# A change to a kernel

A Trainium2 kernel in raw Bass. Each change is traced through the code before it is run; then its result is given, and at the end why.

## The inputs

From the reference program:

~~~python
kernel_name = 'mk_lm_tower_d1_tok_ids768_r4_3c4454'
~~~

The reference program's inputs, by name, type and shape:

~~~text
x: int32 [2, 2048]
L0_tok_color_W: float32 [4, 64]
L0_tok_shape_W: float32 [4, 64]
L0_tok_quantity_W: float32 [4, 64]
L0_tok_special_W: float32 [6, 192]
L0_attn_norm1_w: float32 [192]
L0_attn_in_proj_w: float32 [192, 920]
L0_attn_conv_w: float32 [512, 4]
L0_attn_conv_b: float32 [512]
L0_attn_dt_bias: float32 [24]
L0_attn_A_log: float32 [24]
L0_attn_D: float32 [24]
L0_attn_out_proj_w: float32 [384, 192]
L0_attn_norm2_w: float32 [192]
L0_attn_w_gate: float32 [192, 768]
L0_attn_w_up: float32 [192, 768]
L0_attn_w_down: float32 [768, 192]
L0_ffn_gate_weight: float32 [8, 192]
L0_ffn_gate_bias: float32 [8]
L0_ffn_w1: float32 [8, 128, 192]
L0_ffn_w2: float32 [8, 192, 128]
L0_ffn_w3: float32 [8, 128, 192]
L0_ffn_sw1: float32 [128, 192]
L0_ffn_sw2: float32 [192, 128]
L0_ffn_sw3: float32 [128, 192]
~~~

## The kernel

This version passes the check below. Parts that the changes do not touch are left out, as marked.

~~~python
from contextlib import ExitStack
import concourse.bass as bass
from concourse import mybir
ALU = mybir.AluOpType
ACT = mybir.ActivationFunctionType
AX_X = mybir.AxisListType.X
F32 = mybir.dt.float32
F16 = mybir.dt.float16
BF16 = mybir.dt.bfloat16
I32 = mybir.dt.int32
NB = 2
L = 2048
Q = 128
NC = L // Q
D = 192
DH, DT = 128, D - 128
V = 70
DI = 384
NH, HD = 24, 16
NS = 64
KC = 4
NM = (DI + 2 * NS) // 128
DM = 768
NF = DM // 128
# ... lines 25 to 31 stand in the diff
COL_X = ZD
COL_G = COL_X + NM * 128
COL_U = COL_G + DM
COL_E = COL_U + DM
COL_R = COL_E + (NE + 1) * 2 * NI
COLS = COL_R + NE
HF = NH // 2
UNITS = ((0, 2, 4, 6), (1, 3, 5, 7), (8, 10, 9, 11), (12, 14, 13, 15), (16, 18, 20, 22), (17, 19, 21, 23))
assert sorted(h for unit in UNITS for h in unit) == list(range(NH)) and len(UNITS) == NQ
def unit_heads(q):
    heads = sorted(UNITS[q])
# ... lines 43 to 51 left out
def later(c):
    return not (isinstance(c, int) and c == 0)
# ... lines 54 to 63 left out
def program(nc, tokens, position, vocab_ids, table, weights, norms, conv_w, conv_b, shared_rows, d_skip, w_out, w_down,
            w2, identity, lower_ones, head_rows, pair_rows, spread_rows, out):
    with ExitStack() as ctx:
        def sb(name, shape, dt=F32):
            return ctx.enter_context(nc.sbuf_tensor(name, shape, dt))
        def sem(name):
            return ctx.enter_context(nc.semaphore(name))
# ... lines 71 to 81 left out
        cw_ = sb("cw_", [128, NM, KC])
        cb_ = sb("cb_", [128, NM])
        shared = sb("shared", [128, 2 * NH + NE + NE * NE + NG * NG])
        dtb, alog, gbias = shared[:, 0:NH], shared[:, NH:2 * NH], shared[:, 2 * NH:2 * NH + NE]
        at = 2 * NH + NE
        before8 = shared[:, at:at + NE * NE].rearrange("p (e f) -> p e f", e=NE)
        at += NE * NE
# ... lines 89 to 94 stand in the diff
        w2t = sb("w2t", [128, NE + 1, D])
        idf = sb("idf", [128, 128])
# ... lines 97 to 103 left out
        mhalf = sb("mhalf", [128, 2])
# ... lines 105 to 113 left out
        u_h = sb("u_h", [128, 2, NB * Q], F16)
        u_l = sb("u_l", [128, NB * Q], F16)
        h0 = sb("h0", [128, NB, D])
        xr = sb("xr", [128, NM, NB, KC - 1 + Q])
        warm = sb("warm", [128, 1])
        xa = sb("xa", [128, NM, NB, Q])
        xs = sb("xs", [128, NM, NB, Q])
        bc = sb("bc", [128, NB, Q])
        zs = sb("zs", [128, KT, NB, Q])
        dx = sb("dx", [128, NB, NH])
# ... lines 124 to 134 left out
        ends = sb("ends", [128, 2, NB, NH])
        eend, wend = ends[:, 0], ends[:, 1]
        ecx = sb("ecx", [128, KT, NB, Q])
        lj = sb("lj", [128, NB, 2, 128], F16)
        ri = sb("ri", [128, NB, 2, HF, Q], F16)
# ... lines 140 to 146 stand in the diff
        mr = sb("mr", [128, NER, HG, Q])
        t1 = sb("t1", [128, NB, KT, Q])
        state = sb("state", [128, NB, DI])
        y = sb("y", [128, NB, KT, Q])
# ... lines 151 to 171 left out
        sv = sb("sv", [128, NB, NE])
        gs = sb("gs", [128, NB, NG])
        g_gt = sb("g_gt", [128, NB, NG, NG])
        g_ge = sb("g_ge", [128, NB, NG, NG])
        g_rank = sb("g_rank", [128, NB, NG])
        g_on = sb("g_on", [128, NB, NG, GE])
        e_gt = sb("e_gt", [128, NB, NE, NE])
        e_ge = sb("e_ge", [128, NB, NE, NE])
# ... lines 180 to 195 left out
        bank = [ctx.enter_context(nc.psum_tensor(f"bank{i}", [128, 512], F32)) for i in range(8)]
        p_pair = bank[0:2]
        p_out = bank[2:4]
        p_misc, p_d0, p_d1, p_y = bank[4:8]
        p_d = (p_d0, p_d1)
        in_first, in_small, in_w, in_late = sem("in_first"), sem("in_small"), sem("in_w"), sem("in_late")
        setup_v, setup_a, setup_p = sem("setup_v"), sem("setup_a"), sem("setup_p")
# ... lines 203 to 209 left out
        pre_v, front_v, back_v, pre_p, front_p, back_p, back_a = (sem(n) for n in (
            "pre_v", "front_v", "back_v", "pre_p", "front_p", "back_p", "back_a"))
        h0_copied = sem("h0_copied")
        x_done = [sem(f"x_done{i}") for i in range(2)]
        z_done = [sem(f"z_done{i}") for i in range(2)]
        xr_ready = [sem(f"xr_ready{i}") for i in range(2)]
        dx_ready, dn_ready, de_ready, dl_ready, pab_ready = (sem(n) for n in (
            "dx_ready", "dn_ready", "de_ready", "dl_ready", "pab_ready"))
        am_ready = sem("am_ready")
        xa_ready, halo_kept, xs_ready, b_ready = (sem(n) for n in (
            "xa_ready", "halo_kept", "xs_ready", "b_ready"))
        cum_done, eend_ready = sem("cum_done"), sem("eend_ready")
        cumx_done = [sem(f"cumx_done{i}") for i in range(2)]
        ecx_ready = [sem(f"ecx_ready{i}") for i in range(2)]
        g_done, gm_ready, bt_ready = sem("g_done"), sem("gm_ready"), sem("bt_ready")
# ... lines 225 to 231 stand in the diff
        e_ready = sem("e_ready")
        m_ready = sem("m_ready")
        yq_done = sem("yq_done")
# ... lines 235 to 241 stand in the diff
        y_sum = [sem(f"y_sum{b}") for b in range(NB)]
        y_ready = [sem(f"y_ready{b}") for b in range(NB)]
        m_out, hm_ready, rm_ready, vn_ready, vt_done = (sem(n) for n in (
            "m_out", "hm_ready", "rm_ready", "vn_ready", "vt_done"))
        v_hi_ready, v_hi_tail, v_lo_ready, v_lo_tail = (sem(n) for n in (
            "v_hi_ready", "v_hi_tail", "v_lo_ready", "v_lo_tail"))
        gu_done, sg_ready, gt_ready = sem("gu_done"), sem("sg_ready"), sem("gt_ready")
        mlp_done, h1_ready, stat2_ready, r2_ready, xn_ready, xnt_done = (sem(n) for n in (
            "mlp_done", "h1_ready", "stat2_ready", "r2_ready", "xn_ready", "xnt_done"))
        x_hi_ready, x_hi_tail, x_lo_ready, x_lo_tail = (sem(n) for n in (
# ... lines 252 to 258 stand in the diff
        decay_p, xs_first, out_sum = sem("decay_p"), sem("xs_first"), sem("out_sum")
        tap_ready = [sem(f"tap_ready{i}") for i in range(2)]
# ... lines 261 to 274 left out
        def _(sp):
# ... lines 276 to 288 left out
            def load(c):
# ... lines 290 to 292 left out
                sp.dma_start(tok[:], tokens[:, bass.ds(c * Q, Q)].partition_broadcast(V)).then_inc(tokens_in, 16)
                if later(c):
                    sp.wait_ge(h0_ready, c)
                settle(sp)
                sp.dma_start(pos[:], position[bass.ds(c * Q, Q), :]).then_inc(position_in, 16)
            def sums_in_rows(c):
                if not later(c):
                    sp.wait_ge(setup_v, SETUP_V)
                sp.wait_ge(lj_ready, c + 1)
                settle(sp)
                sp.dma_start(sums.rearrange("b f r i -> r b f i"), lj[0:64]).then_inc(sums_out, 16)
                sp.wait_ge(sums_out, c * 16 + 16)
                settle(sp)
                if later(c):
                    sp.wait_ge(d_done, c * NR)
                settle(sp)
                for b in range(NB):
                    for f in range(2):
# ... lines 311 to 317 stand in the diff
                if later_chunk(p):
                    load(p)
# ... lines 320 to 325 left out
            sp.dma_start(ids[:], vocab_ids).then_inc(in_first, 16)
            sp.dma_start(tab[:], table).then_inc(in_first, 16)
            load(0)
            sp.dma_start(idf[:], identity).then_inc(in_first, 16)
# ... lines 330 to 332 left out
            sp.dma_start(w_raw[:, rest], weights[0:DH, rest]).then_inc(in_late, 16)
            sp.dma_start(wt_raw[0:DT, rest], weights[DH:D, rest]).then_inc(in_late, 16)
            sp.dma_start(wt_raw[DT:128, rest], weights[DH:D, rest]).then_inc(in_late, 16)
# ... lines 336 to 341 left out
        def _(pool):
# ... lines 343 to 365 left out
            def halo(c):
                pool.wait_ge(xa_ready, c + 1)
                settle(pool)
                pool.tensor_copy(xr[:, :, :, 0:KC - 1], xr[:, :, :, Q:Q + KC - 1]).then_inc(halo_kept, 1)
            def weighted_x(c, b):
# ... lines 371 to 375 left out
                pool.tensor_tensor(xw[:, b].rearrange("p (g o d) -> p g o d", o=2, d=HD), blocks,
                                   wend[:, b, :].rearrange("p (g o) -> p g o", o=2).unsqueeze(3)
                                   .to_broadcast([128, NH // 2, 2, HD]), ALU.mult).then_inc(xw_ready[b], 1)
            def decayed(c, b):
                pool.wait_ge(eend_ready, c + 1)
                pool.wait_ge(yi_done[b], c + 1)
                if later(c):
                    pool.wait_ge(s_ready[b], c)
# ... lines 384 to 392 stand in the diff
                pool.wait_ge(zs_ready[1], c + 1)
                pool.tensor_tensor(y[:, b], y[:, b], zs[:, :, b, :], ALU.mult).then_inc(y_ready[b], 1)
            def mixed(c):
                pool.wait_ge(back_a, c * 2 + 2)
                settle(pool)
                pool.tensor_scalar(vv[:], ss[:], 1.0 / D, 1e-6, ALU.mult, ALU.add).then_inc(back_p, 1)
                pool.wait_ge(back_p, c + 1)
                pool.tensor_tensor(rm[:], vv[:], mhalf[:], ALU.pow).then_inc(rm_ready, 1)
# ... lines 401 to 445 left out
            def norm2(b):
                rsqrt(b, stat2_ready, mv2[:, :, 1], 1.0, 1e-5, var2[:], r2[:], front_p, 1, 1, r2_ready)
# ... lines 448 to 474 left out
        def _(act):
            act.wait_ge(in_w, 64)
            act.activation(w_hi[:, 0:COL_G], w_raw[:, 0:COL_G], ACT.Copy, scale=nrm[:, 0:1]).then_inc(w_in_hi, 1)
# ... lines 478 to 483 stand in the diff
                    .then_inc(w_rest_hi, 1)
                act.activation(wt_hi[:, COL_G:COL_E], wt_raw[:, COL_G:COL_E], ACT.Copy, scale=nrm[:, 3:4])\
                    .then_inc(w_rest_hi, 1)
                act.copy(w_hi[:, COL_E:COLS], w_raw[:, COL_E:COLS]).then_inc(w_rest_hi, 1)
                act.copy(wt_hi[:, COL_E:COLS], wt_raw[:, COL_E:COLS]).then_inc(w_rest_hi, 1)
            def split(c, done, src, hi, taken, head, tail):
                act.wait_ge(done, c + 1)
                if later(c):
# ... lines 492 to 513 stand in the diff
                if later(c):
                    act.wait_ge(y_ready[1], c)
                act.activation(zs[:, t], (p_y, p_misc)[i][:, 0:(t.stop - t.start) * NB * Q]
                               .rearrange("p (k b t) -> p k b t", b=NB, t=Q), ACT.Silu).then_inc(zs_ready[i], 1)
            def convolved_first(c):
# ... lines 519 to 525 stand in the diff
                if later(c):
# ... lines 527 to 542 stand in the diff
                    act.wait_ge(dl_ready, c)
# ... lines 544 to 547 left out
                act.activation(dl[:], de[:], ACT.Ln, bias=1.0).then_inc(dl_ready, 1)
# ... lines 549 to 554 left out
            def operands(c):
                act.wait_ge(cum_done, c + 1)
                if later(c):
                    act.wait_ge(d_done, c * NR)
# ... lines 559 to 562 left out
            def decays(c):
# ... lines 564 to 567 left out
                act.activation(ends[:], p_misc[:, 256:256 + 2 * NB * NH].rearrange("p (k b h) -> p k b h", k=2, b=NB),
                               ACT.Exp, scale=-1.0).then_inc(eend_ready, 1)
                for i, t in ((0, slice(0, 2)), (1, slice(2, KT))):
                    act.wait_ge(cumx_done[i], c + 1)
                    if later(c):
                        act.wait_ge(t1_ready[1], c)
# ... lines 574 to 576 left out
            def scan(c, b, between):
                for q in range(NQ):
                    if q in between:
                        between[q]()
                    r = b * NQ + q
                    act.wait_ge(d_done, c * NR + r + 1)
                    if later(c) or r - NER + 1 > 0:
# ... lines 584 to 595 stand in the diff
            def mixed_norm(c):
                act.wait_ge(rm_ready, c + 1)
                if later(c):
                    act.wait_ge(vt_done, c)
                for b in range(NB):
                    ins = act.activation(vn[:, b, :], p_out[0][:, b * D:(b + 1) * D], ACT.Copy, scale=rm[:, b:b + 1])
                ins.then_inc(vn_ready, 1)
            def swiglu(c, p):
                for f in range(NF):
                    act.wait_ge(gu_done, c * NF + f + 1)
                    if f >= 2:
                        act.wait_ge(gt_ready, c * NF + f - 1)
                    else:
                        if later(c):
                            act.wait_ge(hh_ready, c * NX)
                    act.activation(sg[:, f % 2, :], p_pair[f % 2][:, 0:NB * Q], ACT.Silu).then_inc(sg_ready, 1)
# ... lines 612 to 621 left out
            def weigh(c, e):
# ... lines 623 to 625 left out
                elif later(c):
                    act.wait_ge(acc_done, c * NP)
                p = p_out[(e + 1) % 2]
                if e == 0:
                    act.copy(wt_out[:, 0], p[:, 0:NB * D].rearrange("p (b d) -> p b d", b=NB)).then_inc(weighed, 1)
# ... lines 631 to 633 left out
                for b in range(NB):
                    ins = act.activation(wt_out[:, e % NWT, b], p[:, b * D:(b + 1) * D], ACT.Copy,
                                         scale=cw[:, b, e - 1:e])
                ins.then_inc(weighed, 1)
            def experts(c, p):
                for e in range(NX):
                    act.wait_ge(h13_done, c * NX + e + 1)
                    if e >= 2:
                        act.wait_ge(hh_ready, c * NX + e - 1)
                    else:
                        act.wait_ge(gt_ready, c * NF + NF - 1 + e)
# ... lines 645 to 651 stand in the diff
                            gates(p, 1)
# ... lines 653 to 663 left out
            def split_v(b):
                split(b, vt_done, p_out[1], v_h, (gu_done, NF), v_hi_ready, v_hi_tail)
            def split_x(b):
# ... lines 667 to 681 stand in the diff
                    if f is not None:
                        setup_rest()
                    pre_split(p)
                if f is not None:
                    scan(f, 1, {})
                if b is not None:
# ... lines 688 to 698 stand in the diff
                    softplus(p)
# ... lines 700 to 705 left out
        def _(ve):
            pre_steps, front_steps, back_steps = Steps(PRE_V), Steps(FRONT_V), Steps(BACK_V)
            setup_steps = Steps(0)
            def setup_table():
                ve.wait_ge(in_first, 48)
# ... lines 711 to 800 left out
            def convolve_tap(c, m, k):
                if m == 0 and k == 1:
                    front_steps.start()
                if k == 1:
                    ve.wait_ge(tap_ready[m // 2], c + 1)
                else:
                    ve.wait_ge(front_v, front_steps.reached(c))
                last = m == NM - 1 and k == KC - 1
                ve.scalar_tensor_tensor(xa[:, m], xr[:, m, :, k:k + Q], cw_[:, m, k:k + 1], xa[:, m], ALU.mult, ALU.add)\
                    .then_inc(xa_ready if last else front_v, 1)
                if not last:
                    front_steps.next(c)
                else:
                    assert front_steps.n == FRONT_V, front_steps.n
            def steps_dt(c):
# ... lines 816 to 822 stand in the diff
                ve.tensor_scalar(am_[:], dx[:], 0.0, None, ALU.max).then_inc(am_ready, 1)
            def masked_g(c):
                ve.wait_ge(bt_ready, c + 1)
                ve.tensor_tensor(gm[:], p_y[:, 0:NB * Q].rearrange("p (b i) -> p b i", b=NB),
                                 upper[:].unsqueeze(1).to_broadcast([128, NB, Q]), ALU.mult).then_inc(gm_ready, 1)
            def operands(c):
                ve.wait_ge(lj_high, c + 1)
                if later(c):
                    ve.wait_ge(d_done, c * NR)
# ... lines 832 to 846 left out
            def scan(c, b, between):
                for q in range(NQ):
                    r = b * NQ + q
                    ve.wait_ge(e_ready, c * NR + r + 1)
                    if q == 0:
                        ve.wait_ge(gm_ready, c + 1)
                    if later(c) or r - NER + 1 > 0:
                        ve.wait_ge(yq_done, c * NR + r - NER + 1)
                    ve.scalar_tensor_tensor(mr[:, r % NER], er[:, r % NER], 1.0,
                                            gm[:, b, :].unsqueeze(1).to_broadcast([128, HG, Q]), ALU.min, ALU.mult)\
                        .then_inc(m_ready, 1)
                    if q in between:
                        between[q]()
                    if q == (2, 5)[b]:
                        ve.wait_ge(yi_done[b], c + 1)
                        ve.wait_ge(ecx_ready[0], c + 1)
                        ve.wait_ge(ecx_ready[1], c + 1)
                        if later(c):
                            ve.wait_ge(y_sum[b], c)
# ... lines 866 to 875 stand in the diff
                ve.wait_ge(sn_done[b], c + 1)
                ve.wait_ge(s_decayed[b], c + 1)
                ve.tensor_tensor(state[NS:128, b, :], state[NS:128, b, :], p_misc[NS:128, 0:DI], ALU.add).then_inc(s_ready[b], 1)
            def mixed(c):
                ve.wait_ge(vn_ready, c + 1)
                ve.wait_ge(h0_copied, c + 1)
                if later(c):
                    ve.wait_ge(h1_ready, c)
                ve.tensor_tensor(hm[:], p_out[0][:, 0:NB * D].rearrange("p (b d) -> p b d", b=NB), h0[:], ALU.add)\
                    .then_inc(hm_ready, 1)
            def swiglu(c, p):
                for t in range(NF):
                    ve.wait_ge(sg_ready, c * NF + t + 1)
# ... lines 889 to 891 left out
                    ve.tensor_tensor(gt[:, t, :], sg[:, t % 2, :], p_pair[t % 2][:, NB * Q:2 * NB * Q], ALU.mult)\
                        .then_inc(gt_ready, 1)
# ... lines 894 to 918 left out
            def norm2(c):
                second_input(c)
                norm2_stats(c)
            def norm2_apply(c):
                ve.wait_ge(r2_ready, c + 1)
                if later(c):
                    ve.wait_ge(xnt_done, c)
                for b in range(NB):
                    ins = ve.tensor_scalar(xn[:, b, :], h1[:, b, :], mv2[:, b, 0:1], r2[:, b:b + 1], ALU.subtract, ALU.mult)
                ins.then_inc(xn_ready, 1)
            def ranks(c, s, n, before, gt_, ge_, p, m):
                other = s.unsqueeze(2).to_broadcast([128, NB, n, n])
                own = s.unsqueeze(3).to_broadcast([128, NB, n, n])
                prior = before.unsqueeze(1).to_broadcast([128, NB, n, n])
                ve.tensor_tensor(ge_[:], other, own, ALU.is_ge).then_inc(back_v, 1)
                back_steps.next(c)
                if p is not None:
                    convolve_tap(p, m, 1)
                ve.wait_ge(back_v, back_steps.reached(c))
                ve.tensor_tensor(ge_[:], ge_[:], prior, ALU.mult).then_inc(back_v, 1)
                ve.tensor_tensor(gt_[:], other, own, ALU.is_gt).then_inc(back_v, 1)
                back_steps.next(c)
                back_steps.next(c)
                if p is not None:
                    convolve_tap(p, m, 2)
                ve.wait_ge(back_v, back_steps.reached(c))
                ve.tensor_tensor(gt_[:], gt_[:], ge_[:], ALU.max).then_inc(back_v, 1)
                back_steps.next(c)
                if p is not None:
                    convolve_tap(p, m, 3)
                ve.wait_ge(back_v, back_steps.reached(c))
            def route_scores(c):
                ve.wait_ge(th_ready, c + 1)
                ve.tensor_scalar(sc[:], th[:], 0.5, 0.5, ALU.mult, ALU.add).then_inc(back_v, 1)
                ve.wait_ge(back_v, back_steps.next(c))
                ve.tensor_tensor(sv[:], sc[:], gbias.unsqueeze(1).to_broadcast([128, NB, NE]), ALU.add).then_inc(back_v, 1)
                ve.wait_ge(back_v, back_steps.next(c))
                pairs = sv[:].rearrange("p b (g j) -> p b g j", j=GE)
# ... lines 957 to 970 stand in the diff
                ve.tensor_tensor(g_sc[:], on, sc[:], ALU.mult).then_inc(back_v, 1)
# ... lines 972 to 974 left out
                ve.reduce_sum(e_rank[:], e_gt[:], AX_X).then_inc(back_v, 1)
# ... lines 976 to 981 left out
                ve.tensor_scalar(e_sum1[:], e_sum[:], 1e-6, None, ALU.add).then_inc(back_v, 1)
# ... lines 983 to 986 left out
                ve.tensor_tensor(cw[:], e_w[:], e_inv[:].unsqueeze(2).to_broadcast([128, NB, NE]), ALU.mult)\
                    .then_inc(cw_ready, 1)
# ... lines 989 to 994 stand in the diff
                    else:
                        if later(c):
                            ve.wait_ge(ex_done, c * NX)
                    ve.tensor_tensor(hh[:, e % NHH, :], sg[:, e % 2, :], p_pair[e % 2][:, NB * Q:2 * NB * Q], ALU.mult)\
# ... lines 999 to 1006 left out
                    if p is not None:
                        if e == 3:
                            for k in range(1, KC):
                                convolve_tap(p, NM - 1, k)
                        if e == 4:
                            operands(p)
                        if e == 6:
                            scaled_x(p, 0)
# ... lines 1015 to 1028 stand in the diff
                ins.then_inc(out_sum, 1)
            def split_v(b):
                split(b, v_hi_ready, v_hi_tail, p_out[1], v_h, v_l, v_lo_ready, v_lo_tail)
            def split_x(b):
                split(b, x_hi_ready, x_hi_tail, p_out[1], x_h, x_l, x_lo_ready, x_lo_tail)
            def body(p, f, b):
# ... lines 1035 to 1051 left out
                else:
                    pre_norm(p)
                    pre_apply(p)
# ... lines 1055 to 1063 stand in the diff
                    norm2_apply(b)
                if b is not None:
# ... lines 1066 to 1069 left out
                if not later(p):
                    setup_exponents(0)
# ... lines 1072 to 1087 stand in the diff
                        setup_exponents(1)
                    else:
# ... lines 1090 to 1099 left out
        def _(pe):
            def split_products(out_, cols, hi, lo, toks, weights_first):
                parts = ((w_hi[:, cols], hi[:, 0, toks]), (wt_hi[:, cols], hi[:, 1, toks]), (w_hi[:, cols], lo[:, toks]),
                         (w_lo[:, cols], hi[:, 0, toks]), (wt_lo[:, cols], hi[:, 1, toks]))
                for i, (w, x) in enumerate(parts):
                    a, b = (w, x) if weights_first else (x, w)
                    ins = pe.matmul(out_, a, b, start=(i == 0), stop=(i == len(parts) - 1))
                return ins
# ... lines 1108 to 1128 left out
            def project_dt(c, b):
                if not later(c):
                    pe.wait_ge(w_in_hi, 2)
                    pe.wait_ge(w_in_lo, 2)
                pe.wait_ge(u_hi_ready, c + 1)
                pe.wait_ge(u_hi_tail, c + 1)
                pe.wait_ge(u_lo_ready, c + 1)
                pe.wait_ge(u_lo_tail, c + 1)
# ... lines 1137 to 1146 stand in the diff
                pe.wait_ge(u_hi_ready, c + 1)
                pe.wait_ge(u_hi_tail, c + 1)
                pe.wait_ge(u_lo_ready, c + 1)
                pe.wait_ge(u_lo_tail, c + 1)
                if later(c):
                    pe.wait_ge(e_ready, c * NR)
                settle(pe)
                for i in range(2):
# ... lines 1155 to 1158 left out
                    ins.then_inc(x_done[i], 1)
# ... lines 1160 to 1217 left out
            def exponents(c, r):
                b, q = divmod(r, NQ)
                f = q // (NQ // 2)
                if r == 0 and not later(c):
                    pe.wait_ge(setup_v, SETUP_V)
                if r == 0:
                    pe.wait_ge(ri_in, c * 64 + 64)
                if r < 2:
                    pe.wait_ge(ecx_ready[r], c + 1)
                else:
                    pe.wait_ge(e_ready, c * NR + r - 1)
                heads, step = unit_heads(q)
                of = slice(heads[0] - f * HF, heads[-1] - f * HF + 1, step)
                pe.matmul(p_d[r % 2][:].rearrange("p (h i) -> p h i", h=HG), lj[:, b, f, :], ri[:, b, f, of, :],
                          start=True, stop=True).then_inc(d_done, 1)
            def scan(c, b, between, p=None):
                if b == 0:
                    pe.wait_ge(eend_ready, c + 1)
                    pe.wait_ge(gm_ready, c + 1)
# ... lines 1237 to 1246 stand in the diff
                        heads, _ = unit_heads(q)
                        for h in UNITS[q]:
# ... lines 1249 to 1260 stand in the diff
                    pe.wait_ge(u_lo_tail, p + 1)
                if b == 1:
# ... lines 1263 to 1266 left out
                for k in range(KT):
                    ins = pe.matmul(p_misc[:, k * Q:(k + 1) * Q], state[:, b, k * 128:(k + 1) * 128], xs[:, KT, b, :],
                                    start=True, stop=True)
                ins.then_inc(yi_done[b], 1)
            def state_share(c, b):
                pe.wait_ge(xw_ready[b], c + 1)
# ... lines 1273 to 1295 stand in the diff
                    pe.wait_ge(w_rest_hi, 4)
                    pe.wait_ge(w_rest_lo, 4)
# ... lines 1298 to 1302 left out
                def down(f):
                    pe.wait_ge(gt_ready, c * NF + f + 1)
# ... lines 1305 to 1309 left out
                for f in range(NF):
                    if f >= 2:
                        pe.wait_ge(gt_ready, c * NF + f - 1)
                    else:
                        if later(c):
                            pe.wait_ge(hh_ready, c * NX)
# ... lines 1316 to 1318 left out
                    split_products(o[:, NB * Q:2 * NB * Q], slice(COL_U + f * 128, COL_U + (f + 1) * 128), v_h, v_l,
                                   slice(0, NB * Q), True).then_inc(gu_done, 1)
                    if f == 0 and p is not None:
                        pre_embed(p)
                    if f == 4 and p is not None:
                        pre_turn(p)
# ... lines 1325 to 1330 stand in the diff
                transpose_channels(p_out[1], xn, xnt_done)
            def experts(c, p):
# ... lines 1333 to 1336 left out
                pe.wait_ge(h1_ready, c + 1)
                settle(pe)
                if p is not None:
                    pe.wait_ge(dx_ready, p + 1)
                for b in range(NB):
                    ins = split_products(p_out[0][:, b * NE:(b + 1) * NE], slice(COL_R, COLS), x_h, x_l,
                                         slice(b * Q, (b + 1) * Q), False)
                ins.then_inc(router_done, 1)
                def down(e):
                    pe.wait_ge(hh_ready, c * NX + e + 1)
# ... lines 1347 to 1353 stand in the diff
                    ins.then_inc(ex_done, 1)
                for e in range(NX):
                    if e >= 2:
                        pe.wait_ge(hh_ready, c * NX + e - 1)
                    else:
                        pe.wait_ge(gt_ready, c * NF + NF - 1 + e)
                    o, col = p_pair[e % 2], COL_E + e * 2 * NI
                    split_products(o[:, 0:NB * Q], slice(col, col + NI), x_h, x_l, slice(0, NB * Q), True)
                    split_products(o[:, NB * Q:2 * NB * Q], slice(col + NI, col + 2 * NI), x_h, x_l,
                                   slice(0, NB * Q), True).then_inc(h13_done, 1)
# ... lines 1364 to 1374 left out
                down(NX - 2)
                down(NX - 1)
            def body(p, f, b):
                if f is not None:
# ... lines 1379 to 1385 stand in the diff
                    turn_v(b)
                if f is not None:
                    state_share(f, 0)
                if b is not None:
                    swiglu(b, p)
# ... lines 1391 to 1402 stand in the diff
                    if b is None:
                        project_dt(p, None)
# ... lines 1405 to 1414 left out
            pe.wait_ge(in_first, 48)
# ... lines 1416 to 1477 left out
~~~

## The check

Each version is built for the chip and then run in the instruction-level simulator with its race detector on. The run must end, and the outputs must be finite and agree with the reference within bounds. A version can fail by a data race, a semaphore race, a deadlock, NaN or inf, wrong values, a read of memory that it has not written, or a refusal by the build. The simulator fills memory that was never written with NaN and refuses most reads of bytes that still belong to an earlier tile.

## Change 1, to the kernel above

~~~diff
--- before.py
+++ after.py
@@ -25,7 +25,6 @@
 NE, NI = 8, 128
 NG, GE = 4, 2
 HG = 4
-DT_AT = 64
 NQ = NH // HG
 KT = DI // 128
 ZD = DI + NH
@@ -89,6 +88,7 @@
         before4 = shared[:, at:at + NG * NG].rearrange("p (e f) -> p e f", e=NG)
         aexp = sb("aexp", [128, NH])
         dsk = sb("dsk", [128, KT])
+        skip = sb("skip", [128, KT, 128])
         spread16 = sb("spread16", [128, KT, 2, 128], F16)
         wo = sb("wo", [128, DI // 128, D])
         wd = sb("wd", [128, NF, D])
@@ -140,7 +140,6 @@
         gm = sb("gm", [128, NB, Q])
         bt = sb("bt", [128, NB, 128])
         xd = sb("xd", [128, NB, NH, 2 * HD])
-        xk = sb("xk", [128, KT, NB, Q])
         xw = sb("xw", [128, NB, DI])
         NER = 4
         er = sb("er", [128, NER, HG, Q])
@@ -225,7 +224,6 @@
         xt_done = [sem(f"xt_done{b}") for b in range(NB)]
         lj_high, lj_ready = sem("lj_high"), sem("lj_ready")
         xd_ready = [sem(f"xd_ready{b}") for b in range(NB)]
-        xk_ready = sem("xk_ready")
         ri_in, sums_out = sem("ri_in"), sem("sums_out")
         NR = NB * NQ
         d_done = sem("d_done")
@@ -235,7 +233,6 @@
         xw_ready = [sem(f"xw_ready{b}") for b in range(NB)]
         yi_done = [sem(f"yi_done{b}") for b in range(NB)]
         t1_ready = [sem(f"t1_ready{b}") for b in range(NB)]
-        t1_sum = [sem(f"t1_sum{b}") for b in range(NB)]
         sn_done = [sem(f"sn_done{b}") for b in range(NB)]
         s_decayed = [sem(f"s_decayed{b}") for b in range(NB)]
         s_ready = [sem(f"s_ready{b}") for b in range(NB)]
@@ -252,7 +249,8 @@
             "x_hi_ready", "x_hi_tail", "x_lo_ready", "x_lo_tail"))
         router_done, th_ready, cw_ready = sem("router_done"), sem("th_ready"), sem("cw_ready")
         NX = NE + 1
-        NP = NX - 2
+        NP = NX - 4
+        ND = NX - NP
         h13_done, sx_ready, hh_ready, ex_done, acc_done = (sem(n) for n in (
             "h13_done", "sx_ready", "hh_ready", "ex_done", "acc_done"))
         weighed, dt_done = sem("weighed"), sem("dt_done")
@@ -311,7 +309,7 @@
                         sp.dma_start(ri[HF:HF + 4, b, f, :, :],
                                      sums[b, f].rearrange("(g r) i -> g r i", g=4)[:, 0:HF, :]).then_inc(ri_in, 16)
             def store(c):
-                sp.wait_ge(out_sum, c * 2 + 2)
+                sp.wait_ge(out_sum, c * ND + ND)
                 settle(sp)
                 sp.dma_start(out[:, bass.ds(c * Q, Q), :].rearrange("b t d -> t b d"), acc[:]).then_inc(out_written, 16)
             def body(p, f, b):
@@ -384,9 +382,6 @@
                 sv_ = state[:, b, :].rearrange("n (h p) -> n h p", h=NH)
                 pool.tensor_tensor(sv_, sv_, eend[:, b, :].unsqueeze(2).to_broadcast([128, NH, HD]), ALU.mult)\
                     .then_inc(s_decayed[b], 1)
-                pool.wait_ge(t1_ready[b], c + 1)
-                pool.wait_ge(xk_ready, c + 1)
-                pool.tensor_tensor(t1[:, b], t1[:, b], xk[:, :, b, :], ALU.add).then_inc(t1_sum[b], 1)
             def gate(c, b):
                 pool.wait_ge(y_sum[b], c + 1)
                 pool.wait_ge(zs_ready[0], c + 1)
@@ -478,6 +473,9 @@
             act.activation(wt_hi[:, 0:COL_G], wt_raw[:, 0:COL_G], ACT.Copy, scale=nrm[:, 1:2]).then_inc(w_in_hi, 1)
             act.wait_ge(in_small, 16 * N_SMALL)
             act.activation(aexp[:], alog, ACT.Exp).then_inc(setup_a, 1)
+            act.wait_ge(in_first, 48)
+            for k in range(KT):
+                act.activation(skip[:, k], idf[:], ACT.Copy, scale=dsk[:, k:k + 1]).then_inc(setup_a, 1)
             def setup_rest():
                 act.wait_ge(in_late, 96)
                 act.activation(w_hi[:, COL_G:COL_E], w_raw[:, COL_G:COL_E], ACT.Copy, scale=nrm[:, 2:3])\
@@ -492,22 +490,21 @@
                     act.wait_ge(taken[0], c * taken[1])
                 act.copy(hi[:, 0, :], src[:, 0:NB * Q]).then_inc(head, 1)
                 act.copy(hi[DT:128, 1, :], src[DT:128, NB * Q:2 * NB * Q]).then_inc(tail, 1)
-            def convolved_in(c):
-                for i in range(2):
-                    act.wait_ge(x_done[i], c + 1)
-                    if later(c):
-                        act.wait_ge(xa_ready, c)
-                        act.wait_ge(halo_kept, c)
-                    act.copy(xr[:, 2 * i:2 * i + 2, :, KC - 1:KC - 1 + Q],
-                             p_d[i][:].rearrange("p (m b t) -> p m b t", m=2, b=NB)).then_inc(xr_ready[i], 1)
-                    act.wait_ge(xr_ready[i], c + 1)
-                    if later(c):
-                        act.wait_ge(b_ready, c)
-                        act.wait_ge(xs_ready, c)
-                    for m in (2 * i, 2 * i + 1):
-                        ins = act.activation(xa[:, m], xr[:, m, :, 0:Q], ACT.Identity, bias=cb_[:, m:m + 1],
-                                             scale=cw_[:, m, 0:1])
-                    ins.then_inc(tap_ready[i], 1)
+            def convolved_in(c, i):
+                act.wait_ge(x_done[i], c + 1)
+                if later(c):
+                    act.wait_ge(xa_ready, c)
+                    act.wait_ge(halo_kept, c)
+                act.copy(xr[:, 2 * i:2 * i + 2, :, KC - 1:KC - 1 + Q],
+                         p_d[i][:].rearrange("p (m b t) -> p m b t", m=2, b=NB)).then_inc(xr_ready[i], 1)
+                act.wait_ge(xr_ready[i], c + 1)
+                if later(c):
+                    act.wait_ge(b_ready, c)
+                    act.wait_ge(xs_ready, c)
+                for m in (2 * i, 2 * i + 1):
+                    ins = act.activation(xa[:, m], xr[:, m, :, 0:Q], ACT.Identity, bias=cb_[:, m:m + 1],
+                                         scale=cw_[:, m, 0:1])
+                ins.then_inc(tap_ready[i], 1)
             def gates(c, i):
                 t = (slice(0, 2), slice(2, KT))[i]
                 act.wait_ge(z_done[i], c + 1)
@@ -519,7 +516,7 @@
                 act.wait_ge(front_v, c * FRONT_V + 2 * (KC - 1))
                 if later(c):
                     act.wait_ge(xt_done[1], c)
-                    act.wait_ge(xk_ready, c)
+                    act.wait_ge(yq_done, c * NR)
                 act.activation(xs[:, 0:2], xa[:, 0:2], ACT.Silu).then_inc(xs_first, 1)
             def convolved_rest(c):
                 act.wait_ge(xa_ready, c + 1)
@@ -527,16 +524,9 @@
                     act.wait_ge(xt_done[1], c)
                     act.wait_ge(g_done, c)
                     act.wait_ge(yi_done[1], c)
-                    act.wait_ge(xk_ready, c)
+                    act.wait_ge(yq_done, c * NR)
                 act.activation(xs[:, 2:NM], xa[:, 2:NM], ACT.Silu).then_inc(xs_ready, 1)
                 act.activation(bc[NS:128], xa[0:NS, KT], ACT.Silu).then_inc(b_ready, 1)
-            def skipped_x(c):
-                act.wait_ge(xs_ready, c + 1)
-                if later(c):
-                    act.wait_ge(t1_sum[1], c)
-                for k in range(KT):
-                    ins = act.activation(xk[:, k], xs[:, k], ACT.Copy, scale=dsk[:, k:k + 1])
-                ins.then_inc(xk_ready, 1)
             def softplus(c):
                 act.wait_ge(dn_ready, c + 1)
                 if later(c):
@@ -584,12 +574,10 @@
                         act.wait_ge(m_ready, c * NR + r - NER + 1)
                     act.activation(er[:, r % NER], p_d[r % 2][:].rearrange("p (h i) -> p h i", h=HG), ACT.Exp)\
                         .then_inc(e_ready, 1)
-            def mixed(c):
-                act.wait_ge(m_out, c + 1)
-                if later(c):
-                    act.wait_ge(rm_ready, c)
-                for b in range(NB):
+            def mixed(c, b):
+                    act.wait_ge(m_out, c * NB + b + 1)
                     if later(c):
+                        act.wait_ge(rm_ready, c)
                         act.wait_ge(back_a, c * 2)
                     act.activation(junk[:, b, :], p_out[0][:, b * D:(b + 1) * D], ACT.Square, accum_out=ss[:, b:b + 1])\
                         .then_inc(back_a, 1)
@@ -645,7 +633,9 @@
                     act.activation(sg[:, e % 2, :], p_pair[e % 2][:, 0:NB * Q], ACT.Silu).then_inc(sx_ready, 1)
                     if e == 0:
                         route(c)
-                    for out_ in {2: (0,), 8: (5, 6)}.get(e, (e - 3,) if e > 3 else ()):
+                        if p is not None:
+                            convolved_in(p, 1)
+                    for out_ in {2: (0,), 8: ()}.get(e, (e - 3,) if e > 3 else ()):
                         weigh(c, out_)
                     if p is not None:
                         if e == 1:
@@ -667,15 +657,14 @@
                 split(b, xnt_done, p_out[1], x_h, (h13_done, NX), x_hi_ready, x_hi_tail)
             def body(p, f, b):
                 if f is not None:
-                    scan(f, 0, {} if b is None else {2: lambda: mixed(b), 4: lambda: mixed_norm(b)})
+                    scan(f, 0, {} if b is None else {2: lambda: mixed(b, 0), 3: lambda: mixed(b, 1), 4: lambda: mixed_norm(b)})
                 elif b is not None:
-                    mixed(b)
+                    mixed(b, 0)
+                    mixed(b, 1)
                     mixed_norm(b)
                 if b is not None:
                     split_v(b)
                     act.activation(warm[:], mhalf[:, 0:1], ACT.Silu)
-                if f is not None:
-                    skipped_x(f)
                 if b is not None:
                     swiglu(b, p)
                 elif p is not None:
@@ -688,11 +677,13 @@
                     if p is not None:
                         softplus(p)
                     split_x(b)
+                    act.activation(warm[:], mhalf[:, 0:1], ACT.Silu)
                 if p is not None:
-                    convolved_in(p)
+                    convolved_in(p, 0)
                 if b is not None:
                     experts(b, p)
                 elif p is not None:
+                    convolved_in(p, 1)
                     gates(p, 1)
                     gates(p, 0)
                     convolved_first(p)
@@ -816,7 +807,7 @@
                 ve.wait_ge(dt_done, c + 1)
                 if later(c):
                     ve.wait_ge(pab_ready, c)
-                ve.tensor_tensor(dx[:], p_out[0][:, DT_AT:DT_AT + NB * NH].rearrange("p (b h) -> p b h", b=NB),
+                ve.tensor_tensor(dx[:], p_pair[0][:, 0:NB * NH].rearrange("p (b h) -> p b h", b=NB),
                                  dtb.unsqueeze(1).to_broadcast([128, NB, NH]), ALU.add).then_inc(dx_ready, 1)
                 ve.wait_ge(dx_ready, c + 1)
                 ve.scalar_tensor_tensor(dn[:], dx[:], -1.0, dx[:], ALU.mult, ALU.min).then_inc(dn_ready, 1)
@@ -866,10 +857,10 @@
                         ve.tensor_tensor(t1[:, b], p_misc[:, 0:DI].rearrange("p (k i) -> p k i", k=KT), ecx[:, :, b, :],
                                          ALU.mult).then_inc(t1_ready[b], 1)
             def scanned(c, b):
-                ve.wait_ge(t1_sum[b], c + 1)
+                ve.wait_ge(t1_ready[b], c + 1)
                 ve.wait_ge(yq_done, c * NR + (b + 1) * NQ)
                 if later(c):
-                    ve.wait_ge(m_out, c)
+                    ve.wait_ge(m_out, c * NB)
                 ve.tensor_tensor(y[:, b], p_y[:, 0:DI].rearrange("p (k i) -> p k i", k=KT), t1[:, b], ALU.add)\
                     .then_inc(y_sum[b], 1)
             def new_state(c, b):
@@ -957,14 +948,14 @@
                 ve.tensor_tensor(gs[:], pairs[:, :, :, 0], pairs[:, :, :, 1], ALU.add).then_inc(back_v, 1)
                 ve.wait_ge(back_v, back_steps.next(c))
             def route_groups(c, p):
-                ranks(c, gs[:], NG, before4, g_gt, g_ge, p, 2)
+                ranks(c, gs[:], NG, before4, g_gt, g_ge, p, 1)
                 ve.reduce_sum(g_rank[:], g_gt[:], AX_X).then_inc(back_v, 1)
                 ve.wait_ge(back_v, back_steps.next(c))
                 ve.tensor_scalar(g_on[:], g_rank[:].unsqueeze(3).to_broadcast([128, NB, NG, GE]), 1.5, None,
                                  ALU.is_lt).then_inc(back_v, 1)
                 back_steps.next(c)
             def route_experts(c, p):
-                ranks(c, sv[:], NE, before8, e_gt, e_ge, None, None)
+                ranks(c, sv[:], NE, before8, e_gt, e_ge, p, 2)
             def route_weights(c):
                 on = g_on[:].rearrange("p b g j -> p b (g j)")
                 ve.tensor_tensor(e_gt[:], e_gt[:], on.unsqueeze(2).to_broadcast([128, NB, NE, NE]), ALU.mult).then_inc(back_v, 1)
@@ -989,6 +980,8 @@
                 assert back_steps.n == BACK_V, back_steps.n
             def experts(c, p):
                 for e in range(NX):
+                    if e == NX - 1:
+                        weighed_sum(c, NP)
                     ve.wait_ge(sx_ready, c * NX + e + 1)
                     if e >= NHH:
                         ve.wait_ge(ex_done, c * NX + e - NHH + 1)
@@ -1015,14 +1008,14 @@
                             scaled_x(p, 1)
                         if e == 7:
                             masked_g(p)
-                for e in range(NP, NX):
+                for e in range(NP + 1, NX):
                     weighed_sum(c, e)
             def weighed_sum(c, e):
                 ve.wait_ge(ex_done, c * NX + e + 1)
                 if e == NP:
                     ve.wait_ge(acc_done, c * NP + NP)
                 else:
-                    ve.wait_ge(out_sum, c * 2 + e - NP)
+                    ve.wait_ge(out_sum, c * ND + e - NP)
                 for b in range(NB):
                     ins = ve.scalar_tensor_tensor(acc[:, b], p_out[(e + 1) % 2][:, b * D:(b + 1) * D], cw[:, b, e - 1:e],
                                                   acc[:, b], ALU.mult, ALU.add)
@@ -1055,9 +1048,10 @@
                     if not later(p):
                         setup_first()
                     pre_split(p)
-                if f is not None:
-                    scan(f, 1, {} if b is None else {1: lambda: norm2(b), 3: lambda: norm2_apply(b),
-                                                     4: lambda: None if p is None else steps_dt(p)})
+                if b is not None and p is not None:
+                    steps_dt(p)
+                if f is not None:
+                    scan(f, 1, {} if b is None else {1: lambda: norm2(b), 4: lambda: norm2_apply(b)})
                 elif b is not None:
                     second_input(b)
                     norm2_stats(b)
@@ -1072,16 +1066,15 @@
                 if f is not None and b is None:
                     setup_rest(0)
                 if p is not None:
-                    for m in range(2):
-                        for k in range(1, KC):
-                            convolve_tap(p, m, k)
+                    for k in range(1, KC):
+                        convolve_tap(p, 0, k)
                 if b is not None:
                     experts(b, p)
                 elif p is not None:
                     steps_dt(p)
                     if f is not None:
                         setup_rest(1)
-                    for m in range(2, NM):
+                    for m in range(1, NM):
                         for k in range(1, KC):
                             convolve_tap(p, m, k)
                     if not later(p):
@@ -1137,10 +1130,10 @@
                 if later(c):
                     pe.wait_ge(dx_ready, c)
                 if b is not None:
-                    pe.wait_ge(h1_ready, b + 1)
+                    pe.wait_ge(gt_ready, b * NF + NF - 1)
                 settle(pe)
                 for i in range(NB):
-                    ins = split_products(p_out[0][:, DT_AT + i * NH:DT_AT + (i + 1) * NH], slice(DI, ZD), u_h, u_l,
+                    ins = split_products(p_pair[0][:, i * NH:(i + 1) * NH], slice(DI, ZD), u_h, u_l,
                                          slice(i * Q, (i + 1) * Q), False)
                 ins.then_inc(dt_done, 1)
             def project_in_x(c):
@@ -1237,10 +1230,13 @@
                     pe.wait_ge(bt_ready, c + 1)
                 else:
                     pe.wait_ge(y_sum[0], c + 1)
+                if b == 0 and not later(c):
+                    pe.wait_ge(setup_a, 1 + KT)
                 for first in range(0, NQ, 2):
                     for q in (first, first + 1):
-                        if b * NQ + q + 2 < NR:
+                        if 3 < b * NQ + q + 2 < NR:
                             exponents(c, b * NQ + q + 2)
+                    skipped_x(b, first // 2)
                     for q in (first, first + 1):
                         r = b * NQ + q
                         pe.wait_ge(m_ready, c * NR + r + 1)
@@ -1249,12 +1245,16 @@
                             row = h * HD % 128 // 32 * 32
                             k = h * HD // 128
                             ins = pe.matmul(p_y[row:row + 32, k * Q:(k + 1) * Q], xd[:, b, h, :],
-                                            mr[:, r % NER, heads.index(h), :], start=(h % 2 == 0), stop=(h % 2 == 1))
+                                            mr[:, r % NER, heads.index(h), :], start=False, stop=(h % 2 == 1),
+                                            skip_group_check=True)
                         ins.then_inc(yq_done, 1)
+                        if q in between:
+                            between[q]()
                     if first == 0:
                         state_read(c, b, p)
-                    if first + 1 in between:
-                        between[first + 1]()
+            def skipped_x(b, k):
+                pe.matmul(p_y[:, k * Q:(k + 1) * Q], skip[:, k], xs[:, k, b, :], start=True, stop=False,
+                          skip_group_check=True)
             def state_read(c, b, p):
                 if p is not None:
                     pe.wait_ge(u_lo_ready, p + 1)
@@ -1273,23 +1273,21 @@
                 pe.wait_ge(t1_ready[b], c + 1)
                 settle(pe)
                 pe.matmul(p_misc[:, 0:DI], bt[:, b, :], xw[:, b, :], start=True, stop=True).then_inc(sn_done[b], 1)
-            def project_out(c):
-                if not later(c):
-                    pe.wait_ge(in_late, 96)
-                    pe.wait_ge(dx_ready, 2)
-                pe.wait_ge(y_ready[0], c + 1)
-                pe.wait_ge(y_ready[1], c + 1)
-                if later(c):
-                    pe.wait_ge(out_sum, c * 2 - 1)
-                for b in range(NB):
-                    for k in range(DI // 128):
-                        ins = pe.matmul(p_out[0][:, b * D:(b + 1) * D], y[:, b, k, :], wo[:, k, :],
-                                        start=(k == 0), stop=(k == DI // 128 - 1))
+            def project_out(c, b):
+                if b == 0:
+                    if not later(c):
+                        pe.wait_ge(in_late, 96)
+                    if later(c):
+                        pe.wait_ge(out_sum, c * ND - 1)
+                pe.wait_ge(y_ready[b], c + 1)
+                for k in range(DI // 128):
+                    ins = pe.matmul(p_out[0][:, b * D:(b + 1) * D], y[:, b, k, :], wo[:, k, :],
+                                    start=(k == 0), stop=(k == DI // 128 - 1))
                 ins.then_inc(m_out, 1)
             def turn_v(c):
                 pe.wait_ge(vn_ready, c + 1)
                 if later(c):
-                    pe.wait_ge(out_sum, c * 2)
+                    pe.wait_ge(out_sum, c * ND)
                 transpose_channels(p_out[1], vn, vt_done)
             def swiglu(c, p):
                 if not later(c):
@@ -1325,6 +1323,8 @@
                     if f >= 2:
                         down(f - 2)
                 down(NF - 2)
+                if p is not None:
+                    project_dt(p, c)
                 down(NF - 1)
             def turn_x(c):
                 pe.wait_ge(xn_ready, c + 1)
@@ -1347,7 +1347,10 @@
                     if e == 1:
                         pe.wait_ge(th_ready, c + 1)
                     if e >= 2:
-                        pe.wait_ge(weighed, c * NP + e - 1)
+                        if e - 2 < NP:
+                            pe.wait_ge(weighed, c * NP + e - 1)
+                        else:
+                            pe.wait_ge(out_sum, c * ND + e - 1 - NP)
                     for b in range(NB):
                         ins = pe.matmul(p_out[(e + 1) % 2][:, b * D:(b + 1) * D], hh[:, e % NHH, b * Q:(b + 1) * Q],
                                         w2t[:, e, :], start=True, stop=True)
@@ -1379,7 +1382,13 @@
                     exponents(f, 0)
                     exponents(f, 1)
                 if b is not None:
-                    project_out(b)
+                    project_out(b, 0)
+                if f is not None:
+                    exponents(f, 2)
+                if b is not None:
+                    project_out(b, 1)
+                if f is not None:
+                    exponents(f, 3)
                 if f is not None:
                     scan(f, 0, {} if b is None else {3: lambda: turn_v(b)})
                 elif b is not None:
@@ -1391,12 +1400,8 @@
                 else:
                     pre_embed(p)
                     pre_turn(p)
-                def tokens_steps_and_turn():
-                    if p is not None:
-                        project_dt(p, b)
-                    turn_x(b)
-                if f is not None:
-                    scan(f, 1, {} if b is None else {3: tokens_steps_and_turn}, p)
+                if f is not None:
+                    scan(f, 1, {} if b is None else {4: lambda: turn_x(b)}, p)
                 elif b is not None:
                     turn_x(b)
                 if p is not None:
~~~

### Trace

1. The diff, in order.
   - `DT_AT` goes. `skip` [128, KT, 128] is added, and `xk`, `xk_ready` and `t1_sum` go.
   - `NP` goes from 7 to 5, `ND` = 4 is new, and `store` waits `out_sum` at c*4+4.
   - Pool loses the `t1 + xk` add.
   - ACT builds `skip` from `idf` and `dsk`, with `setup_a` +3. `convolved_in` takes a half `i`. The `xs` writers wait `yq_done`. `mixed` takes a batch `b`. The `weigh` schedule changes.
   - VE: dt is read from `p_pair[0]`; `scanned` waits `t1_ready` and `m_out` at c*NB. The convolution taps move and `weighed_sum(c, 5)` moves into the loop. `steps_dt` moves before scan 1.
   - PE: `project_dt` moves into `swiglu` and `p_pair[0]`. `skipped_x` opens each third of `p_y`, and head matmuls use start=False. `project_out` is split by batch with two `m_out` increments. `exponents` 2 and 3 are hoisted. `down` waits `out_sum` late.

2. `skip`: who writes it and its sources? `act.wait_ge(in_first, 48)` covers ids, tab and idf (3 x 16). `in_small` is waited just above, which covers small inputs; the dma of `dsk` itself is in left-out lines. PE waits `setup_a` at 1 + KT = 4, that is aexp plus three copies, before the first use. Closed on the printed lines. Space: `skip` takes 1536 bytes per partition and `xk` gave back 3*2*128*4 = 3072, so SBUF shrinks.

3. Does `skipped_x` start=True destroy an open sum? The Trainium skill's PSUM page states that a first matmul clears the bits of the whole bank on its quadrants, but not the data. For first=0 the units are heads 0 to 7, so k = h*16//128 = 0. For first=2, heads 8 to 15, k=1. For first=4, heads 16 to 23, k=2. Each third is finished before the next start, and its data remains. Head h=0 writes rows 0 to 31 onto bits set by the skip matmul, so it adds. `skip[:, k]` is diagonal, so the product is dsk times xs, the former `xk`. The arithmetic holds.

4. Is `xs` overwritten early? Both ACT writers wait `yq_done` at c*NR, whose last increment follows the last skip matmul on the in-order PE. `p_y` is free: b=0 waits `gm_ready`, b=1 waits `y_sum[0]`. Closed.

5. dt in `p_pair[0]`: is the bank free? NF=6, so f=4 is its last swiglu use. The wait `gt_ready` at b*6+5 is met after VE has consumed f=4, and that multiplication follows `sg_ready` from ACT. f=5 sits in `p_pair[1]`. Then `experts` waits `dx_ready` at p+1 before reusing the bank for e=0. VE runs `pre_split(p)` before `steps_dt(p)`, so `dt_done` does not wait behind it. Closed.

6. Expert counts for c=0. `weigh` is called for e=2: 0, then e=4..7: 1, 2, 3, 4, which is five = NP. `down(6)` waits `weighed` 5. `down(7)` waits `out_sum` 1, given by `weighed_sum(0, 5)` at the head of VE's e=8 trip. That needs `ex_done` 6 (`down(5)`) and `acc_done` 5, none of which needs VE's e=8. `down(8)` waits 2, given by e=6. At the end `out_sum` is 4. For c=1, `project_out` waits 4-1 = 3, the sum of e=7, which is the last reader of `p_out[0]`; `turn_v` waits 4. No cycle and no early reuse.

7. Convolution order: VE runs m=0 before `experts`, m=1 in `route_groups`, m=2 in `route_experts`, m=3 at e=3. ACT issues `convolved_in(p, 1)` after `route(c)` at e=0, before taps 2 and 3 need `tap_ready[1]`. `convolved_first` waits 2*(KC-1) = 6 steps, which is m=0 and m=1. Closed.

8. Exponents: PE issues r = 0, 1, 2, 3 ahead, r=2 after `e_ready` 1 and r=3 after `e_ready` 2. In `scan` the test `3 < b*NQ+q+2` resumes at r=4. ACT's q=3 entry needs `m_out` 2, which PE supplies before r=3. No deadlock.

9. Split `project_out`: is the bank shared while ACT reads? `p_out[0]` is one bank of 512 fp32. PE writes columns 0:192 for batch 0 and increments `m_out` to 1. ACT then may run `mixed(b, 0)`: `act.wait_ge(m_out, c * NB + b + 1)`, reading `p_out[0][:, 0:192]`, all partitions. PE proceeds to `project_out(b, 1)`, whose waits are only `y_ready[b]`; the `out_sum` wait is under `if b == 0`. It writes `p_out[0][:, 192:384]`: other columns, same bank, same four quadrants.

10. Does something else order that pair? `exponents(f, 2)` lies between on PE and waits `e_ready` at c*NR+1, the exp of r=0. ACT's order is exp 0, exp 1, `mixed(b, 0)`, exp 2, `mixed(b, 1)`. `e_ready` 1 precedes `mixed(b, 0)`, so it gives no order. `y_ready[1]` belongs to the gate of the earlier front pass and cannot follow a read that itself waits for `project_out(b, 0)`. `back_a` is waited by Pool, not by PE. In the drain with f None, PE issues both batches back to back while ACT is released by the first increment. No line orders the Square read against the second batch's writes.

11. Does disjoint column range excuse it? The Trainium skill's PSUM page says any TensorE write paired with a ScalarE read on one bank and quadrant collides, disjoint columns included. The kernel before released `m_out` only after both batches, so ACT read a quiet bank. The timing makes overlap likely too: PE's three fp32 matmuls of the second batch run near ACT's exp 1 and Square.

12. Other users of the new `m_out`: `scanned` waits c*NB, both batches of all earlier chunks, before rewriting `y`. `mixed_norm` follows `rm_ready`, so after both Squares. These close.

13. Forecast: the sums, counts and buffer lifetimes hold. What stays open is ACT's Square of batch 0 reading `p_out[0]` while PE writes batch 1 into that bank, unordered in every chunk. A race detector that counts PSUM banks should stop on it; one that looks at bytes alone would let the version through.

Verdict before the run: it fails with a data race (chance of passing: 23 in 100).

### Result

The version failed with a data race.

~~~text
PsumBankConflict: PSUM bank conflict (core 0): Activation READ(bank2) and the earlier PE WRITE(bank2) both use PSUM bank 2, partitions 0-31, and nothing orders them: the earlier instruction is PE instruction #241 and engine Activation is only synchronized with PE instructions through #237.
Prior Instruction I-2955 :  PE Matmult out=[dt.float32@bank2_set+192:[[512, 128], [1, 192]]] in=[dt.float32@wo_set+384:[[576, 128], [1, 192]], dt.float32@y_set+640:[[768, 128], [1, 128]]] start_tensor_calc=False stop_tensor_calc=True tile_size=(128, 128) tile_position=(0, 0)  update:S[m_out]++1
Current Instruction I-726 : ACT Activation wait:S[m_out]>=1 out=[dt.bfloat16@junk_set:[[384, 128], [1, 192]], dt.float32@ss_set:[[2, 128], [1, 1]]] in=[dt.float32@bank2_set:[[512, 128], [1, 192]], 0, 1, 0] func=ActivationFunctionType.Square  update:S[back_a]++1
~~~

## Trying a fix

Step 9 found this: bank2 is `p_out[0]`, I-726 is batch 0's Square released by `m_out` >= 1, and PE #241 (I-2955, columns from 192) is batch 1's last product. ACT must wait for both increments; PE needs no added wait.

~~~diff
--- before.py
+++ after.py
@@ -576,5 +576,5 @@
                         .then_inc(e_ready, 1)
             def mixed(c, b):
-                    act.wait_ge(m_out, c * NB + b + 1)
+                    act.wait_ge(m_out, c * NB + NB)
                     if later(c):
                         act.wait_ge(rm_ready, c)
~~~

Both Squares now follow batch 1's last product, in the loop and in the drain. ACT waits at q=2 after `e_ready` 2; PE reaches the second `m_out` needing only `e_ready` 1 and `y_ready[1]`, so no cycle appears. No count or space changes, and the split, the hoisted exponents and the two Square places stay. The remaining risk is a later fault that this stop hid, likely in left-out lines. Chance of passing: 82 in 100.

The patched version passed the check.

The pass confirms that ACT waiting for both increments orders the pair; the patched version was not run on a chip. It is a cure. It gives up batch 0's Square overlapping batch 1's product, and the wait in `mixed(b, 1)` now asks for nothing new. "needing only `e_ready` 1 and `y_ready[1]`" holds just from the first `m_out` on: before it come, among others, the waits of `exponents` 0 and 1, `y_ready[0]` and, in later chunks, `out_sum`.

## Why change 1 failed

The deciding rule is the Trainium skill's PSUM page: accesses by two engines to one bank and quadrant must not overlap, so a semaphore has to guard the bank and quadrant, not the columns. Before the change, the one increment after both products did that. A run on a chip would go wrong when the accesses overlap: the page measured the collision error and wrong reads for this engine pair.

The trace in hindsight. Steps 9 to 11 decided it and hold: the early increment, the shared bank, and the missing order. The result settles step 13's doubt: the detector counts banks. Step 2 says "Closed on the printed lines" although it leaves the load of `dsk` to unprinted ones; steps 6 and 7 also lean on call places not printed. Step 11's timing remark was an estimate and was not needed. In step 8, ACT's need for `m_out` 2 moves from q=3 to q=2 in the patched version, and the order it gives for PE still avoids a deadlock. The pass showed no second fault.

To carry over. When one completion increment is split so that a reader starts on part of a PSUM tile, check whether the producer's remaining writes land in the same bank and quadrant with nothing to order them against the read; different columns give no protection.
